# Latent attention: the place of the paired output product relative to the transpose of the preceding head, on the tensor, scalar and vector engines

A Trainium2 kernel in raw Bass, reviewed for correctness before it was run.

## The reference

~~~python
import numpy as np
import jax
import jax.numpy as jnp
def _softmax(x, axis=-1):
    return jax.nn.softmax(x, axis=axis)
def _gelu(x):
    return jax.nn.gelu(x, approximate=True)
def _silu(x):
    return jax.nn.silu(x)
def _sigmoid(x):
    return jax.nn.sigmoid(x)
def _layernorm(x, axis=-1, eps=1e-05):
    m = jnp.mean(x, axis=axis, keepdims=True)
    v = jnp.var(x, axis=axis, keepdims=True)
    return (x - m) / jnp.sqrt(v + eps)
def _scatter_add(tgt, idx, src, axis=0):
    return tgt.at[idx].add(src)
def _segment_sum(src, seg, n):
    return jax.ops.segment_sum(src, seg, n)
kernel_name = 'mk_macaron_d2_jaxref_r8_98b5f8'
def setup_inputs(seed: int=0):
    np.random.seed(seed)
    _w = jnp.asarray
    def _L0_attn_setup():
        import jax, jax.numpy as jnp
        import numpy as np
        B, S, HID = (2, 256, 256)
        NH, D_NOPE, D_ROPE, D_Q, D_V, LORA = (16, 128, 64, 192, 128, 64)
        SCALE = D_Q ** (-0.5)
        EPS = 1e-06
        def _rms_norm(x, weight, eps=EPS):
            xf = x.astype(jnp.float32)
            var = jnp.mean(xf * xf, axis=-1, keepdims=True)
            return (weight * (xf * jax.lax.rsqrt(var + eps))).astype(x.dtype)
        def _rotate_half(x):
            half = x.shape[-1] // 2
            return jnp.concatenate([-x[..., half:], x[..., :half]], axis=-1)
        key = jax.random.key(seed)
        ks = jax.random.split(key, 5)
        return {'hidden_states': jax.random.normal(ks[0], (B, S, HID), dtype=jnp.float32), 'Wq': jax.random.normal(ks[1], (NH * D_Q, HID), dtype=jnp.float32) * 0.02, 'Wkva': jax.random.normal(ks[2], (LORA + D_ROPE, HID), dtype=jnp.float32) * 0.02, 'kv_a_norm_weight': jnp.ones((LORA,), dtype=jnp.float32), 'Wkvb': jax.random.normal(ks[3], (NH * (D_NOPE + D_V), LORA), dtype=jnp.float32) * 0.02, 'Wo': jax.random.normal(ks[4], (HID, NH * D_V), dtype=jnp.float32) * 0.02, 'cos': jnp.ones((1, D_ROPE), dtype=jnp.float32), 'sin': jnp.zeros((1, D_ROPE), dtype=jnp.float32)}
    _L0_attn_in = _L0_attn_setup()
    def _L0_ffn_setup():
        import jax, jax.numpy as jnp
        import numpy as np
        def ternary_quantize(t, threshold, scale):
            return jnp.where(t > threshold, scale, jnp.where(t < -threshold, -scale, 0.0)).astype(t.dtype)
        key = jax.random.key(seed)
        k1, k2, k3 = jax.random.split(key, 3)
        B, S, D = (4, 512, 256)
        x = jax.random.normal(k1, (B, S, D), dtype=jnp.float32)
        weight = jax.random.normal(k2, (D, D), dtype=jnp.float32) * 0.02
        rram_variation = jax.random.normal(k3, (D, D), dtype=jnp.float32) * 0.05
        return {'x': x, 'weight': weight, 'rram_variation': rram_variation}
    _L0_ffn_in = _L0_ffn_setup()
    def _L1_attn_setup():
        import jax, jax.numpy as jnp
        import numpy as np
        key = jax.random.key(seed)
        ks = jax.random.split(key, 5)
        B, S, D = (1, 512, 256)
        H, Dh = (16, 128)
        scale = 1.0 / np.sqrt(D).astype(np.float32)
        return {'x': jax.random.normal(ks[0], (B, S, D), dtype=jnp.float32), 'W_K': jax.random.normal(ks[1], (H, Dh, D), dtype=jnp.float32) * scale, 'W_Q': jax.random.normal(ks[2], (H, Dh, D), dtype=jnp.float32) * scale, 'W_V': jax.random.normal(ks[3], (H, Dh, D), dtype=jnp.float32) * scale, 'W_O': jax.random.normal(ks[4], (D, H * Dh), dtype=jnp.float32) * scale}
    _L1_attn_in = _L1_attn_setup()
    def _L1_ffn_setup():
        import jax, jax.numpy as jnp
        import numpy as np
        NUM_EXPERTS = 128
        NUM_KEPT = 48
        TOP_K = 8
        HIDDEN = 256
        INTER = 96
        CAP = 96
        BATCH, SEQ = (2, 128)
        key = jax.random.key(seed)
        k1, k2, k3, k4 = jax.random.split(key, 4)
        hidden_states = jax.random.normal(k1, (BATCH, SEQ, HIDDEN), jnp.float32)
        gate_weight = jax.random.normal(k2, (NUM_EXPERTS, HIDDEN), jnp.float32) * 0.02
        gate_up_proj = jax.random.normal(k3, (NUM_KEPT, 2 * INTER, HIDDEN), jnp.float32) * 0.02
        down_proj = jax.random.normal(k4, (NUM_KEPT, HIDDEN, INTER), jnp.float32) * 0.02
        o2n = -np.ones(NUM_EXPERTS, np.int32)
        o2n[np.arange(NUM_KEPT) * 2] = np.arange(NUM_KEPT, dtype=np.int32)
        old_to_new = jnp.asarray(o2n)
        return {'hidden_states': hidden_states, 'gate_weight': gate_weight, 'gate_up_proj': gate_up_proj, 'down_proj': down_proj, 'old_to_new': old_to_new}
    _L1_ffn_in = _L1_ffn_setup()
    _d = {'L0_attn_hidden_states': _L0_attn_in['hidden_states'], 'L0_attn_Wq': _L0_attn_in['Wq'], 'L0_attn_Wkva': _L0_attn_in['Wkva'], 'L0_attn_kv_a_norm_weight': _L0_attn_in['kv_a_norm_weight'], 'L0_attn_Wkvb': _L0_attn_in['Wkvb'], 'L0_attn_Wo': _L0_attn_in['Wo'], 'L0_attn_cos': _L0_attn_in['cos'], 'L0_attn_sin': _L0_attn_in['sin'], 'L0_ffn_weight': _L0_ffn_in['weight'], 'L0_ffn_rram_variation': _L0_ffn_in['rram_variation'], 'L1_attn_W_K': _L1_attn_in['W_K'], 'L1_attn_W_Q': _L1_attn_in['W_Q'], 'L1_attn_W_V': _L1_attn_in['W_V'], 'L1_attn_W_O': _L1_attn_in['W_O'], 'L1_ffn_gate_weight': _L1_ffn_in['gate_weight'], 'L1_ffn_gate_up_proj': _L1_ffn_in['gate_up_proj'], 'L1_ffn_down_proj': _L1_ffn_in['down_proj'], 'L1_ffn_old_to_new': _L1_ffn_in['old_to_new']}
    _x0 = _d['L0_attn_hidden_states']
    _d['L0_attn_hidden_states'] = jax.random.normal(jax.random.fold_in(jax.random.key(seed), 1), (4, 512, 256), dtype=_x0.dtype)
    del _x0
    return _d
def reference(L0_attn_hidden_states, L0_attn_Wq, L0_attn_Wkva, L0_attn_kv_a_norm_weight, L0_attn_Wkvb, L0_attn_Wo, L0_attn_cos, L0_attn_sin, L0_ffn_weight, L0_ffn_rram_variation, L1_attn_W_K, L1_attn_W_Q, L1_attn_W_V, L1_attn_W_O, L1_ffn_gate_weight, L1_ffn_gate_up_proj, L1_ffn_down_proj, L1_ffn_old_to_new):
    def _L0_attn_ref(hidden_states, Wq, Wkva, kv_a_norm_weight, Wkvb, Wo, cos, sin):
        import jax, jax.numpy as jnp
        import numpy as np
        B, S, HID = (2, 256, 256)
        NH, D_NOPE, D_ROPE, D_Q, D_V, LORA = (16, 128, 64, 192, 128, 64)
        SCALE = D_Q ** (-0.5)
        EPS = 1e-06
        def _rms_norm(x, weight, eps=EPS):
            xf = x.astype(jnp.float32)
            var = jnp.mean(xf * xf, axis=-1, keepdims=True)
            return (weight * (xf * jax.lax.rsqrt(var + eps))).astype(x.dtype)
        def _rotate_half(x):
            half = x.shape[-1] // 2
            return jnp.concatenate([-x[..., half:], x[..., :half]], axis=-1)
        b, s, _ = hidden_states.shape
        q = (hidden_states @ Wq.T).reshape(b, s, NH, D_Q).transpose(0, 2, 1, 3)
        q_nope, q_pe = (q[..., :D_NOPE], q[..., D_NOPE:])
        ckv = hidden_states @ Wkva.T
        compressed_kv, k_pe = (ckv[..., :LORA], ckv[..., LORA:])
        k_pe = k_pe.reshape(b, s, 1, D_ROPE).transpose(0, 2, 1, 3)
        kv = _rms_norm(compressed_kv, kv_a_norm_weight) @ Wkvb.T
        kv = kv.reshape(b, s, NH, D_NOPE + D_V).transpose(0, 2, 1, 3)
        k_nope, v = (kv[..., :D_NOPE], kv[..., D_NOPE:])
        q_pe = q_pe * cos + _rotate_half(q_pe) * sin
        k_pe = k_pe * cos + _rotate_half(k_pe) * sin
        q_full = jnp.concatenate([q_nope, q_pe], axis=-1)
        k_full = jnp.concatenate([k_nope, jnp.broadcast_to(k_pe, (b, NH, s, D_ROPE))], axis=-1)
        scores = jnp.einsum('bhqd,bhkd->bhqk', q_full, k_full) * SCALE
        causal = jnp.tril(jnp.ones((s, s), dtype=bool))
        scores = jnp.where(causal, scores, jnp.finfo(scores.dtype).min)
        attn = jax.nn.softmax(scores.astype(jnp.float32), axis=-1).astype(v.dtype)
        out = jnp.einsum('bhqk,bhkd->bhqd', attn, v)
        out = out.transpose(0, 2, 1, 3).reshape(b, s, NH * D_V)
        return out @ Wo.T
    def _L0_ffn_ref(x, weight, rram_variation):
        import jax, jax.numpy as jnp
        import numpy as np
        def ternary_quantize(t, threshold, scale):
            return jnp.where(t > threshold, scale, jnp.where(t < -threshold, -scale, 0.0)).astype(t.dtype)
        TH_X, SC_X = (0.33, 0.5)
        TH_W, SC_W = (0.2, 0.6)
        x_q = ternary_quantize(x, TH_X, SC_X)
        w_q = ternary_quantize(weight, TH_W, SC_W)
        w_rram = w_q + rram_variation
        return jnp.einsum('bsd,od->bso', x_q, w_rram)
    def _L1_attn_ref(x, W_K, W_Q, W_V, W_O):
        import jax, jax.numpy as jnp
        import numpy as np
        b, pos, d_model = x.shape
        d_head = W_K.shape[1]
        k = jnp.einsum('ihd,bpd->biph', W_K, x)
        q = jnp.einsum('ihd,bpd->biph', W_Q, x)
        v = jnp.einsum('ihd,bpd->biph', W_V, x)
        scores = jnp.einsum('biph,biqh->biqp', k, q)
        mask = jnp.tril(jnp.ones((pos, pos), dtype=x.dtype))
        masked = scores * mask - jnp.float32(10000000000.0) * (1.0 - mask)
        attn = jax.nn.softmax(masked / jnp.sqrt(jnp.float32(d_head)), axis=-1)
        z = jnp.einsum('biqp,biph->biqh', attn, v)
        z_flat = jnp.transpose(z, (0, 2, 1, 3)).reshape(b, pos, -1)
        out = jnp.einsum('df,bqf->bqd', W_O, z_flat)
        return out
    def _L1_ffn_ref(hidden_states, gate_weight, gate_up_proj, down_proj, old_to_new):
        import jax, jax.numpy as jnp
        import numpy as np
        NUM_EXPERTS = 128
        NUM_KEPT = 48
        TOP_K = 8
        HIDDEN = 256
        INTER = 96
        CAP = 96
        BATCH, SEQ = (2, 128)
        B, S, H = hidden_states.shape
        x = hidden_states.reshape(-1, H)
        T = x.shape[0]
        logits = x @ gate_weight.T
        logits = jnp.where(old_to_new[None, :] == -1, -jnp.inf, logits)
        probs = jax.nn.softmax(logits.astype(jnp.float32), axis=-1).astype(logits.dtype)
        top_v, top_i = jax.lax.top_k(probs, TOP_K)
        top_v = top_v / jnp.sum(top_v, axis=-1, keepdims=True)
        sel_new = old_to_new[top_i]
        E = gate_up_proj.shape[0]
        flat_e = sel_new.reshape(-1)
        flat_w = top_v.reshape(-1)
        tok = jnp.repeat(jnp.arange(T), TOP_K)
        oh = (flat_e[:, None] == jnp.arange(E)[None, :]).astype(jnp.int32)
        pos = jnp.sum(jnp.cumsum(oh, axis=0) * oh, axis=-1) - 1
        valid = pos < CAP
        pos_c = jnp.where(valid, pos, CAP)
        xb = jnp.zeros((E, CAP + 1, H), x.dtype).at[flat_e, pos_c].set(x[tok])
        xb = xb[:, :CAP]
        gu = jnp.einsum('ech,eoh->eco', xb, gate_up_proj)
        g, u = jnp.split(gu, 2, axis=-1)
        h = jax.nn.silu(g) * u
        out = jnp.einsum('eci,ehi->ech', h, down_proj)
        y = out[flat_e, jnp.minimum(pos_c, CAP - 1)]
        w = flat_w * valid.astype(flat_w.dtype)
        final = jnp.zeros_like(x).at[tok].add(y * w[:, None])
        return final.reshape(B, S, H)
    x = L0_attn_hidden_states
    x = x + 0.5 * _L0_ffn_ref(_layernorm(x, axis=-1), L0_ffn_weight, L0_ffn_rram_variation)
    x = x + _L0_attn_ref(_layernorm(x, axis=-1), L0_attn_Wq, L0_attn_Wkva, L0_attn_kv_a_norm_weight, L0_attn_Wkvb, L0_attn_Wo, L0_attn_cos, L0_attn_sin)
    x = x + 0.5 * _L0_ffn_ref(_layernorm(x, axis=-1), L0_ffn_weight, L0_ffn_rram_variation)
    x = x + 0.5 * _L1_ffn_ref(_layernorm(x, axis=-1), L1_ffn_gate_weight, L1_ffn_gate_up_proj, L1_ffn_down_proj, L1_ffn_old_to_new)
    x = x + _L1_attn_ref(_layernorm(x, axis=-1), L1_attn_W_K, L1_attn_W_Q, L1_attn_W_V, L1_attn_W_O)
    x = x + 0.5 * _L1_ffn_ref(_layernorm(x, axis=-1), L1_ffn_gate_weight, L1_ffn_gate_up_proj, L1_ffn_down_proj, L1_ffn_old_to_new)
    return x
_drawn_inputs = setup_inputs
def setup_inputs(seed=0):
    import zlib
    import numpy as np
    out = dict(_drawn_inputs(seed))
    spreads = {'L0_attn_kv_a_norm_weight': (1.0, 0.6),
     'L0_attn_cos': (1.0, 0.6),
     'L0_attn_sin': (0.0, 0.8)}
    factors = {'L0_attn_Wq': 8.0,
     'L1_ffn_gate_weight': 8.0,
     'L1_ffn_gate_up_proj': 8.0,
     'L1_ffn_down_proj': 8.0}
    for name, (base, spread) in spreads.items():
        noise = np.random.default_rng([zlib.crc32(name.encode()), seed]).standard_normal(out[name].shape)
        drawn = base * np.exp(spread * noise) if base else spread * noise
        out[name] = jnp.asarray(drawn.astype(out[name].dtype))
    for name, factor in factors.items():
        out[name] = (out[name] * factor).astype(out[name].dtype)
    return out
~~~

## The kernel before

This version passed the check below.

Parts that the change does not touch are left out, as marked.

~~~python
from contextlib import ExitStack
import numpy as np
import concourse.bass as bass
from concourse import mybir
F32 = mybir.dt.float32
F16 = mybir.dt.float16
BF16 = mybir.dt.bfloat16
I32 = mybir.dt.int32
U32 = mybir.dt.uint32
ALU = mybir.AluOpType
ACT = mybir.ActivationFunctionType
X = mybir.AxisListType.X
P = 128
T, D = 2048, 256
NT = T // P
S, B = 512, 4
TPB = S // P
KD = D // P
H = 16
NOPE, ROPE, LORA, DV = 128, 64, 64, 128
E_OLD, E, INTER, CAP, TOPK = 128, 48, 96, 96, 8
SLOTS = E * CAP
W_SCALE = 1024.0
P_SCALE = 4096.0
O_SCALE = 16.0
FREE = 1
Q_AT = {3: 0, 2: 512, 0: 896, 1: 1024}
K_AT = {0: 0, 1: 512, 3: 896, 2: 1024}
CAUSAL = 1280
# ... lines 30 to 42 left out
def prepare(nc, d, G, sem, sb, ps):
# ... lines 44 to 48 left out
    ZR = 12
# ... lines 50 to 121 left out
def absorb(nc, d, G, sem, sb, ps):
# ... lines 123 to 127 left out
    HPB = 4
# ... lines 129 to 246 left out
def tiles(nc, d, G, sem, sb, ps, tag, ffn=False, latent=False, route=False):
    def s(name, used=True):
        return sem(f"{tag}_{name}") if used else None
    W = TPB * D
# ... lines 251 to 263 left out
    LN_CHAIN, FFN_CHAIN = 2, 2
    with ExitStack() as c, nc.Block(f"tiles_{tag}") as block:
# ... lines 266 to 284 left out
        if route:
# ... lines 286 to 301 left out
            CHAIN = 20
# ... lines 303 to 532 left out
def experts(nc, d, G, sem, sb, ps, tag):
    def s(name):
        return sem(f"{tag}_{name}")
    EC = 4
    NCH = E // EC
    SW = 256
# ... lines 539 to 542 left out
    CHAIN = 3
    with ExitStack() as c, nc.Block(f"experts_{tag}") as block:
# ... lines 545 to 574 left out
        LOADS = 16 * (EC + 2)
# ... lines 576 to 631 left out
                    dve.wait_ge(e_ready, n + 1)
                    ch.link(dve.tensor_scalar(e[:, :, :], e[:, :, :], 1.0, None, ALU.add))
                    ch.link(dve.reciprocal(e[:, :, :], e[:, :, :]))
                    ch.link(dve.tensor_tensor(e[:, :, :], gu_ps[0:INTER, :, 0:CAP], e[:, :, :], ALU.mult))
                    dve.tensor_tensor(hid[:, :, :], gu_ps[0:INTER, :, CAP:2 * CAP], e[:, :, :], ALU.mult).then_inc(h_ready, 1)
                    ch.end()
                    dve.wait_ge(y_mm, n + 1)
                    dve.wait_ge(stored[par], 16 * (it + 1))
                    dve.tensor_copy(ys[par][:, :, :], y_ps[0:CAP, :, :]).then_inc(y_ready, 1)
    NB = 4
    gathered = [s(f"gathered{i}") for i in range(NB)]
    cleared, combined, cchain = s("cleared"), s("combined"), s("combine_chain")
    with ExitStack() as c, nc.Block(f"combine_{tag}") as block:
        y = [sb(f"y{i}", [P, TOPK, D], F32, c) for i in range(NB)]
        @block.gpsimd
        def _(pool):
            pool.wait_ge(cleared, NB)
            for t in range(NT):
                if t >= NB:
                    pool.wait_ge(combined, t - NB + 1)
                for k in range(TOPK):
                    at = t * TOPK + k
                    pool.indirect_dma_start(
                        out=y[t % NB][:, k, :], out_offset=None, in_=d["scratch_b"],
                        in_offset=bass.IndirectOffsetOnAxis(ap=G["slot"][:, at:at + 1], axis=0),
                        bounds_check=SLOTS - 1, oob_is_err=False).then_inc(gathered[t % NB], 16)
        @block.vector
        def _(dve):
            for i in range(NB):
                dve.memset(y[i][:, :, :], 0.0).then_inc(cleared, 1)
            with dve.Fori(0, NT // NB) as it:
                for i in range(NB):
                    dve.wait_ge(gathered[i], 16 * TOPK * (it + 1))
                    at = (it * NB + i) * D
                    for k in range(TOPK):
                        xt = G["x"][:, dyn(at, D)]
                        ins = dve.scalar_tensor_tensor(xt, y[i][:, k, :], G["slot_w"][:, dyn((it * NB + i) * TOPK + k, 1)],
                                                       xt, ALU.mult, ALU.add)
                        if k < TOPK - 1:
                            ins.then_inc(cchain, 1)
                            dve.wait_ge(cchain, (it * NB + i) * (TOPK - 1) + k + 1)
                    ins.then_inc(combined, 1)
def load_l1(nc, d, G, sem, sb, ps, c):
    raw_in = [sem(f"raw_in{i}") for i in range(4)]
    high, low = sem("l1_high"), sem("l1_low")
    for n in ("w_q", "w_k", "w_v"):
        G[n] = sb(n, [P, KD, 2, H * P], F16, c)
    G["w_o"] = sb("w_o", [P, H, 2, D], F16, c)
    with ExitStack() as c1, nc.Block("load_l1") as block:
        raw = [sb(f"raw{i}", [P, 4096], F32, c1) for i in range(2)]
        src = [d[n].rearrange("(k p) q -> p k q", p=P) for n in ("wqT", "wkT", "wvT")]
        src.append(d["woT1"].rearrange("(h r) o -> r h o", r=P))
        shape = [(KD, H * P)] * 3 + [(H, D)]
        view = [raw[i % 2][:, :].rearrange("p (a b) -> p a b", a=shape[i][0]) for i in range(4)]
        parts = [G[n] for n in ("w_q", "w_k", "w_v", "w_o")]
        @block.sync
        def _(sp):
            for i in range(4):
                if i >= 2:
                    sp.wait_ge(low, i - 1)
                sp.dma_start(view[i], src[i]).then_inc(raw_in[i], 16)
        @block.scalar
        def _(act):
            for i in range(4):
                act.wait_ge(raw_in[i], 16)
                act.activation(parts[i][:, :, 0, :], view[i], ACT.Copy, scale=W_SCALE).then_inc(high, 1)
        @block.vector
        def _(dve):
            for i in range(4):
                dve.wait_ge(high, i + 1)
                dve.scalar_tensor_tensor(parts[i][:, :, 1, :], view[i], W_SCALE, parts[i][:, :, 0, :],
                                         ALU.mult, ALU.subtract).then_inc(low, 1)
def attention(nc, d, G, sem, sb, ps, tag, latent):
    def s(name):
        return sem(f"{tag}_{name}")
    NPROJ = 1 if latent else 3
    NO = H // 2 if latent else H
    scale = (NOPE + ROPE if latent else DV) ** -0.5
    proj_mm, proj_hi, proj_done = s("proj_mm"), s("proj_hi"), s("proj_done")
    s_mm, max_ready, exp_done, rinv_ready, p_ready = s("scores_mm"), s("max_ready"), s("exp_done"), s("rinv_ready"), s("p_ready")
    turned, t_hi, t_done = s("p_turned"), s("pT_hi"), s("pT_done")
    o_mm, o_hi, o_done, y_mm, y_done = s("o_mm"), s("o_hi"), s("o_done"), s("y_mm"), s("y_done")
    v_ready = s("v_ready") if latent else None
    hT = G["hT"]
    order = (3, 2, 0, 1)
    PIECES = 4
    HALVES = 2
    QUERY, KEYS, VALUES = range(3)
    def proj_count(b, h, which):
        if latent:
            return b * H + h
        if which == VALUES:
            return b * 3 * H + (2 * H + h if isinstance(h, int) and h >= H - 2 else h * 3 + 5)
        if which == KEYS:
            return b * 3 * H + (1 + h if isinstance(h, int) and h < 2 else h * 3 - 2)
        return b * 3 * H + h * 3
    with ExitStack() as c, nc.Block(f"attention_{tag}") as block:
        qT = [sb(f"qT{i}", [P, 2, S], F16, c) for i in range(2)]
        if latent:
            v = [sb("v_batch", [P, TPB, 2, LORA], F16, c)] * 2
        else:
            kTh = [sb(f"kTh{i}", [P, 2, S], F16, c) for i in range(2)]
            v = [sb(f"v{i}", [P, TPB, 2, P], F16, c) for i in range(2)]
        p = [sb(f"p{i}", [P, CAUSAL], F32, c) for i in range(2)]
        pT = [sb(f"pT{i}", [P, 2, CAUSAL], F16, c) for i in range(2)]
        nmax = [sb(f"nmax{i}", [P, TPB], F32, c) for i in range(2)]
        scaled = sb("scaled", [P, 2], F32, c)
        total = [sb(f"total{i}", [P, TPB], F32, c) for i in range(2)]
        rinv = [sb(f"rinv{i}", [P, TPB], F32, c) for i in range(2)]
        oT = sb("oT", [P, NO, 2, S], F16, c)
        s_ps = ps("s_ps", [P, 1536], F32, c)
        t_ps = ps("pt_ps", [P, 1536], F32, c)
        o_ps = ps("o_ps", [P, S], F32, c)
        a_ps = ps("a_ps", [P, S], F32, c)
        def heads(eng, step, finish, start):
            with eng.Fori(0, B) as b:
                start(b)
                step(b, 0, 0)
                step(b, 1, 1)
                with eng.Fori(2, H - 4, 2) as h:
                    step(b, h, 0)
                    step(b, h + 1, 1)
                for h in range(H - 4, H):
                    step(b, h, h % 2)
                finish(b)
        def inner(h):
            return not isinstance(h, int)
        def first(b, h, par, project):
            if not inner(h) and h == 0:
                project(b, 0, 0, QUERY)
                if latent:
                    project(b, 1, 1, QUERY)
                else:
                    project(b, 0, 0, KEYS)
                    project(b, 1, 1, KEYS)
        @block.tensor
        def _(pe):
            def project(b, h, par, which):
                pe.wait_ge(proj_done, FREE + proj_count(b, h, which))
                tok = dyn(b * S, S)
                if which != VALUES:
                    w = G["q_w"] if latent else (G["w_q"], G["w_k"])[which]
                    for k in range(KD):
                        for a, x in ((0, 0), (0, 1), (1, 0)):
                            last = pe.matmul(a_ps[:, :], w[:, k, a, dyn(h * P, P)], hT[:, k, x, tok],
                                             start=k + a + x == 0, stop=k * a == 1)
                else:
                    for j in range(TPB):
                        for k in range(KD):
                            for a, x in ((0, 0), (0, 1), (1, 0)):
                                last = pe.matmul(a_ps[:, j * P:(j + 1) * P], hT[:, k, a, dyn(b * S + j * P, P)],
                                                 G["w_v"][:, k, x, dyn(h * P, P)], start=k + a + x == 0, stop=k * a == 1)
                last.then_inc(proj_mm, 1)
            def scores(b, h, par):
                n = b * H + h
                last_made = KEYS if not latent and not inner(h) and h == 0 else QUERY
                pe.wait_ge(proj_done, FREE + proj_count(b, h, last_made) + 1)
                if not inner(h) and h == 0:
                    pe.wait_ge(y_done, FREE + b)
                for i, upto in zip(order, (1, 3, 3, 4)):
                    pe.wait_ge(exp_done, n * PIECES + upto)
                    cols = (i + 1) * P
                    here = s_ps[:, Q_AT[i]:Q_AT[i] + cols]
                    for e, (a, x) in enumerate(((0, 0), (0, 1), (1, 0))):
                        keys = G["kT"][:, x, dyn(b * S, cols)] if latent else kTh[par][:, x, 0:cols]
                        last = pe.matmul(here, qT[par][:, a, i * P:(i + 1) * P], keys, start=e == 0, stop=e == 2)
                        if e == 0:
                            pe.matmul(s_ps[:, Q_AT[i] + i * P:Q_AT[i] + cols], G["ident_b"][:, :], G["mask_b"][:, :],
                                      start=False, stop=False)
                    last.then_inc(s_mm, 1)
            def turn(b, h, par):
                n = b * H + h
                pe.wait_ge(p_ready, n * PIECES + PIECES)
                for half, tiles in enumerate(((0,), (1, 3, 2))):
                    pe.wait_ge(t_done, n * HALVES + half + 1)
                    for j in tiles:
                        for i in range(j, TPB):
                            at = K_AT[j] + (i - j) * P
                            last = pe.transpose(t_ps[:, at:at + P], p[par][:, Q_AT[i] + j * P:Q_AT[i] + (j + 1) * P],
                                                G["ident"][:, :])
                    last.then_inc(turned, 1)
            def outputs(b, h, pars):
                pe.wait_ge(t_done, (b * H + h) * HALVES + 2 * HALVES)
                if not latent:
                    pe.wait_ge(proj_done, FREE + proj_count(b, h, VALUES) + 1)
                pe.wait_ge(o_done, FREE + b * NO + ((h >> 1) if latent else h))
                rows = P // len(pars)
                for j in range(TPB):
                    for e, (a, x) in enumerate(((0, 0), (0, 1), (1, 0))):
                        for side, par in enumerate(pars):
                            last = pe.matmul(o_ps[side * rows:(side + 1) * rows, j * P:S], v[par][:, j, a, :],
                                             pT[par][:, x, K_AT[j]:K_AT[j] + (TPB - j) * P],
                                             start=j + e == 0, stop=j == TPB - 1 and e == 2)
                last.then_inc(o_mm, 1)
            def step(b, h, par):
                first(b, h, par, project)
                scores(b, h, par)
                if latent:
                    if inner(h) or h < H - 2:
                        project(b, h + 2, par, QUERY)
                    if par == 1 and (inner(h) or h >= 3):
                        outputs(b, h - 2, (0, 1))
                elif inner(h) or h >= 1:
                    project(b, h - 1, 1 - par, VALUES)
                if inner(h) or h >= 1:
                    turn(b, h - 1, 1 - par)
                if latent:
                    return
                if inner(h) or h < H - 1:
                    project(b, h + 1, 1 - par, QUERY)
                if inner(h) or h >= 2:
                    outputs(b, h - 2, (par,))
                if inner(h) or h < H - 2:
                    project(b, h + 2, par, KEYS)
            def finish(b):
                turn(b, H - 1, 1)
                if not latent:
                    project(b, H - 1, 1, VALUES)
                    outputs(b, H - 2, (0,))
                outputs(b, H - 1, (0, 1) if latent else (1,))
                pe.wait_ge(o_done, FREE + (b + 1) * NO)
                w = G["vo_w"] if latent else G["w_o"]
                for i in range(TPB):
                    for m in range(NO):
                        for a, x in ((0, 0), (0, 1), (1, 0)):
                            last = pe.matmul(s_ps[:, i * D:(i + 1) * D], oT[:, m, a, i * P:(i + 1) * P], w[:, m, x, :],
                                             start=m + a + x == 0, stop=m == NO - 1 and a == 1)
                last.then_inc(y_mm, 1)
            def start(b):
                if latent:
                    pe.wait_ge(v_ready, b + 1)
            for free in (proj_done, o_done, y_done):
                pe.sem_inc(free, FREE)
            pe.sem_inc(exp_done, PIECES)
            pe.sem_inc(t_done, HALVES)
            heads(pe, step, finish, start)
        def proj_out(par, which):
            if which == QUERY:
                return (lambda part: qT[par][:, part, :]), a_ps[:, :]
            if which == KEYS:
                return (lambda part: kTh[par][:, part, :]), a_ps[:, :]
            return (lambda part: v[par][:, :, part, :]), a_ps[:, :].rearrange("p (j d) -> p j d", j=TPB)
        def proj_scale(which):
            return (scale if which == QUERY else 1.0) / W_SCALE
        def o_part(at, part):
            return oT[:, at, part, :] if isinstance(at, int) else oT[:, dyn(at, 1), part, :].rearrange("p a c -> p (a c)")
        def step_of(project, scored, turn, inverse, outputs):
            def step(b, h, par):
                first(b, h, par, project)
                scored(b, h, par)
                if latent:
                    if inner(h) or h < H - 2:
                        project(b, h + 2, par, QUERY)
                    if par == 1 and (inner(h) or h >= 3):
                        outputs(b, h - 2)
                elif inner(h) or h >= 1:
                    project(b, h - 1, 1 - par, VALUES)
                inverse(b, h, par)
                if inner(h) or h >= 1:
                    turn(b, h - 1, 1 - par)
                if latent:
                    return
                if inner(h) or h < H - 1:
                    project(b, h + 1, 1 - par, QUERY)
                if inner(h) or h >= 2:
                    outputs(b, h - 2)
                if inner(h) or h < H - 2:
                    project(b, h + 2, par, KEYS)
            def finish(b):
                turn(b, H - 1, 1)
                if not latent:
                    project(b, H - 1, 1, VALUES)
                    outputs(b, H - 2)
                outputs(b, H - 1)
            return step, finish
        @block.scalar
        def _(act):
            def project(b, h, par, which):
                act.wait_ge(proj_mm, proj_count(b, h, which) + 1)
                to, src = proj_out(par, which)
                act.activation(to(0), src, ACT.Copy, scale=proj_scale(which)).then_inc(proj_hi, 1)
            def exps(b, h, par):
                for i, upto in zip(order, (1, 3, 3, 4)):
                    act.wait_ge(max_ready, (b * H + h) * PIECES + upto)
                    cols = (i + 1) * P
                    act.activation(p[par][:, Q_AT[i]:Q_AT[i] + cols], s_ps[:, Q_AT[i]:Q_AT[i] + cols], ACT.Exp,
                                   bias=nmax[par][:, i:i + 1], accum_out=total[par][:, i:i + 1]).then_inc(exp_done, 1)
            def turn(b, h, par):
                n = b * H + h
                for half, (lo, hi) in enumerate(((0, 512), (512, CAUSAL))):
                    act.wait_ge(turned, n * HALVES + half + 1)
                    act.activation(pT[par][:, 0, lo:hi], t_ps[:, lo:hi], ACT.Copy).then_inc(t_hi, 1)
            def outputs(b, h):
                at = (h >> 1) if latent else h
                act.wait_ge(o_mm, b * NO + at + 1)
                act.activation(o_part(at, 0), o_ps[:, :], ACT.Copy, scale=O_SCALE / P_SCALE).then_inc(o_hi, 1)
            def start(b):
                if latent:
                    act.wait_ge(y_mm, FREE + b)
                    act.activation(v[0][:, :, :, :], G["c"][:, dyn(b * TPB, TPB), :, 0:LORA], ACT.Copy).then_inc(v_ready, 1)
            act.sem_inc(y_mm, FREE)
            heads(act, *step_of(project, exps, turn, lambda b, h, par: None, outputs), start)
        @block.vector
        def _(dve):
            def project(b, h, par, which):
                dve.wait_ge(proj_hi, proj_count(b, h, which) + 1)
                to, src = proj_out(par, which)
                dve.scalar_tensor_tensor(to(1), src, proj_scale(which), to(0), ALU.mult, ALU.subtract).then_inc(proj_done, 1)
            def maxima(b, h, par):
                n = b * H + h
                for i, upto in zip(order, (1, 3, 3, 4)):
                    dve.wait_ge(s_mm, n * PIECES + upto)
                    dve.tensor_reduce(nmax[par][:, i:i + 1], s_ps[:, Q_AT[i]:Q_AT[i] + (i + 1) * P], X, ALU.max,
                                      negate=True).then_inc(max_ready, 1)
            def inverse(b, h, par):
                dve.wait_ge(exp_done, (b * H + h) * PIECES + 2 * PIECES)
                dve.reciprocal(rinv[par][:, :], total[par][:, :]).then_inc(rinv_ready, 1)
            def turn(b, h, par):
                n = b * H + h
                for half, (lo, hi) in enumerate(((0, 512), (512, CAUSAL))):
                    dve.wait_ge(t_hi, n * HALVES + half + 1)
                    dve.tensor_tensor(pT[par][:, 1, lo:hi], t_ps[:, lo:hi], pT[par][:, 0, lo:hi],
                                      ALU.subtract).then_inc(t_done, 1)
            def outputs(b, h):
                at = (h >> 1) if latent else h
                dve.wait_ge(o_hi, b * NO + at + 1)
                dve.scalar_tensor_tensor(o_part(at, 1), o_ps[:, :], O_SCALE / P_SCALE, o_part(at, 0), ALU.mult,
                                         ALU.subtract).then_inc(o_done, 1)
            step, last_outputs = step_of(project, maxima, turn, inverse, outputs)
            def finish(b):
                last_outputs(b)
                dve.wait_ge(y_mm, FREE + b + 1)
                dve.scalar_tensor_tensor(G["x"][:, dyn(b * TPB * D, TPB * D)], s_ps[:, 0:TPB * D], 1 / (W_SCALE * O_SCALE),
                                         G["x"][:, dyn(b * TPB * D, TPB * D)], ALU.mult, ALU.add).then_inc(y_done, 1)
            heads(dve, step, finish, lambda b: None)
        @block.gpsimd
        def _(pool):
            def step(b, h, par):
                pool.wait_ge(rinv_ready, b * H + h + 1)
                pool.tensor_tensor(scaled[:, par:par + 1], rinv[par][:, 0:1], rinv[par][:, 0:1], ALU.add)
                for i in order:
                    part = p[par][:, Q_AT[i]:Q_AT[i] + (i + 1) * P]
                    pool.tensor_scalar(part, part, rinv[par][:, i:i + 1], P_SCALE, ALU.mult, ALU.mult).then_inc(p_ready, 1)
            heads(pool, step, lambda b: None, lambda b: None)
def build(nc, d, out, until=99):
    ctx = ExitStack()
    with ctx:
        held = []
        def sem(name):
            held.append(nc.alloc_semaphore(name=name))
            return held[-1]
        def renew_semaphores():
            nc.clear_and_free_semaphores(held)
            held.clear()
            nc.all_engine_barrier()
        taken = set(d)
        def fresh(name):
            while name in taken:
                name += "_"
            taken.add(name)
            return name
        def sb(name, shape, dt=F32, c=ctx):
            return c.enter_context(nc.sbuf_tensor(fresh(name), shape, dt))
        def ps(name, shape, dt=F32, c=ctx):
            return c.enter_context(nc.psum_tensor(fresh(name), shape, dt))
        G = {"spare": sb("spare", [P, 1])}
        G["x"] = sb("x", [P, NT * D])
        G["ident"] = sb("ident", [P, P])
        G["ident_h"] = sb("ident_h", [P, P], F16)
        G["ident_b"] = sb("ident_b", [P, P], BF16)
        G["mask_b"] = sb("mask_b", [P, P], BF16)
        G["ffn_w"] = sb("ffn_w", [P, KD, 3, D], BF16)
        G["gate"] = sb("gate", [P, KD, 2, E], F16)
        G["absent"] = sb("absent", [P, E])
        G["tri_b"] = sb("tri_b", [P, P], BF16)
        G["ones_b"] = sb("ones_b", [P, P], BF16)
        G["hT"] = sb("hT", [P, KD, 2, T], F16)
        G["slot"] = sb("slot", [P, NT * TOPK], U32)
        G["slot_w"] = sb("slot_w", [P, NT * TOPK])
        prepare(nc, d, G, sem, sb, ps)
        if until > 1:
            with ExitStack() as c0:
                G["kT"] = sb("kT", [P, 2, T], F16, c0)
                G["c"] = sb("c_nat", [P, NT, 2, P], F16, c0)
                G["q_w"] = sb("q_w", [P, KD, 2, H * P], F16, c0)
                G["vo_w"] = sb("vo_w", [P, H // 2, 2, D], F16, c0)
                G["kv_w"] = sb("kv_w", [P, KD, 2, P], F16, c0)
                G["c_norm"] = sb("c_norm", [P, LORA], F32, c0)
                absorb(nc, d, G, sem, sb, ps)
                tiles(nc, d, G, sem, sb, ps, "a", ffn=True, latent=True)
                if until > 2:
                    attention(nc, d, G, sem, sb, ps, "l0", latent=True)
        if until > 3:
            tiles(nc, d, G, sem, sb, ps, "b", ffn=True, route=True)
        for rnd in range(2):
            if until > 4 + 2 * rnd:
                experts(nc, d, G, sem, sb, ps, f"m{rnd}")
            if rnd == 0 and until > 5:
                renew_semaphores()
                with ExitStack() as c1:
                    load_l1(nc, d, G, sem, sb, ps, c1)
                    tiles(nc, d, G, sem, sb, ps, "c")
                    attention(nc, d, G, sem, sb, ps, "l1", latent=False)
                tiles(nc, d, G, sem, sb, ps, "d", route=True)
        stored = sem("stored")
        with nc.Block("store") as block:
            @block.sync
            def _(sp):
                sp.dma_start(out.rearrange("(t p) d -> p t d", p=P), G["x"][:, :].rearrange("p (t d) -> p t d", d=D)).then_inc(stored, 16)
                sp.wait_ge(stored, 16)
kernel_until = 99
def kernel(**inputs):
    import numpy as _np
    import concourse.bacc as _bacc
    from concourse.bass_utils import run_bass_kernel_spmd as _run
    a = {k: _np.asarray(v) for k, v in inputs.items()}
    wq = a["L0_attn_Wq"]
    heads = wq.reshape(H, NOPE + ROPE, D)
    def turned(name):
        w = a[name]
        return w.reshape(-1, w.shape[-1]).T
    arrays = {
        "x": a["L0_attn_hidden_states"].reshape(T, D),
        "wq": wq,
        "wpeT": heads[:, NOPE:].transpose(2, 0, 1).reshape(D, H * ROPE),
        "kvaT": a["L0_attn_Wkva"][:LORA].T,
        "kpe_w": a["L0_attn_Wkva"][LORA:],
        "c_norm": _np.broadcast_to(a["L0_attn_kv_a_norm_weight"], (P, LORA)),
        "kvb": a["L0_attn_Wkvb"],
        "woT": turned("L0_attn_Wo"),
        "cos": a["L0_attn_cos"],
        "sin": a["L0_attn_sin"],
        "ffn_wT": turned("L0_ffn_weight"),
        "rramT": turned("L0_ffn_rram_variation"),
        "wkT": turned("L1_attn_W_K"),
        "wqT": turned("L1_attn_W_Q"),
        "wvT": turned("L1_attn_W_V"),
        "woT1": turned("L1_attn_W_O"),
        "gate_w": a["L1_ffn_gate_weight"],
        "gupT": a["L1_ffn_gate_up_proj"].transpose(0, 2, 1),
        "downT": a["L1_ffn_down_proj"].transpose(0, 2, 1),
        "o2n": a["L1_ffn_old_to_new"].reshape(E_OLD, 1),
    }
    arrays = {k: _np.ascontiguousarray(v) for k, v in arrays.items()}
    nc = _bacc.Bacc("TRN2", target_bir_lowering=False, num_devices=1)
    d = {k: nc.dram_tensor(k, v.shape, mybir.dt.from_np(v.dtype), kind="ExternalInput").ap() for k, v in arrays.items()}
    for name in ("scratch_a", "scratch_b"):
        d[name] = nc.dram_tensor(name, (SLOTS, D), F32).ap()
    out = nc.dram_tensor("out", (T, D), F32, kind="ExternalOutput").ap()
    build(nc, d, out, kernel_until)
    r = _run(nc, [arrays], core_ids=[0])
    return r.results[0]["out"].reshape(B, S, D)
~~~

## The change

In the latent attention, the output product of a finished pair of heads moves from before to after the `turn` of the preceding head within a step. The tensor engine then issues the transposes earlier, so the scalar and vector engines can split the transposed probabilities while the output matmuls run. The scalar and vector engines take the same new order through `step_of`, and the order now matches the one the non-latent path already uses.

~~~diff
--- before.py
+++ after.py
@@ -828,15 +828,15 @@
                 scores(b, h, par)
                 if latent:
                     if inner(h) or h < H - 2:
                         project(b, h + 2, par, QUERY)
-                    if par == 1 and (inner(h) or h >= 3):
-                        outputs(b, h - 2, (0, 1))
                 elif inner(h) or h >= 1:
                     project(b, h - 1, 1 - par, VALUES)
                 if inner(h) or h >= 1:
                     turn(b, h - 1, 1 - par)
                 if latent:
+                    if par == 1 and (inner(h) or h >= 3):
+                        outputs(b, h - 2, (0, 1))
                     return
                 if inner(h) or h < H - 1:
                     project(b, h + 1, 1 - par, QUERY)
                 if inner(h) or h >= 2:
@@ -881,16 +881,16 @@
                 scored(b, h, par)
                 if latent:
                     if inner(h) or h < H - 2:
                         project(b, h + 2, par, QUERY)
-                    if par == 1 and (inner(h) or h >= 3):
-                        outputs(b, h - 2)
                 elif inner(h) or h >= 1:
                     project(b, h - 1, 1 - par, VALUES)
                 inverse(b, h, par)
                 if inner(h) or h >= 1:
                     turn(b, h - 1, 1 - par)
                 if latent:
+                    if par == 1 and (inner(h) or h >= 3):
+                        outputs(b, h - 2)
                     return
                 if inner(h) or h < H - 1:
                     project(b, h + 1, 1 - par, QUERY)
                 if inner(h) or h >= 2:
~~~

## The check

The check is the build for the chip, then a run in the instruction-level simulator with its race detector on. The run must end, and the outputs must be finite and agree with the reference within bounds. The ways it can end:

A. it passes
B. a data race: two accesses to the same memory (SBUF, PSUM or DRAM) that nothing orders, a PSUM bank conflict among them
C. a semaphore race: a wait that different increments can meet, or an increment or clear that is not ordered with a wait and can change what the wait sees
D. deadlock or hang: instructions wait on each other for ever, whether the build finds the cycle, the simulator stops, or the run times out
E. NaN or inf turns up in an output or on the way
F. wrong values: finite, but they differ from the reference by more than the check allows
G. a read of memory that was never written or still holds another tile's data, or an access out of bounds
H. the build refuses the kernel: no space, an operand or instruction that the hardware rules do not allow, or a check of the builder such as low-precision accumulation
I. the chip stops the program with an error

## The review, before the run

**What moved.** Three streams change: the tensor engine's `step`, and the scalar and vector streams through `step_of`. All three now run `turn(b, h - 1, 1 - par)` before the output stage of the pair that ends at head `h - 2`. GpSimd is untouched.

**pT, the riskiest buffer.** There are two buffers, `pT = [... for i in range(2)]`, one per head parity.
- `turn` writes them: ScalarE fills part 0 and VectorE fills part 1.
- The tensor engine reads them in `outputs`. The latent call passes `(0, 1)`, so one output stage reads both buffers.

Take b = 0, h = 3, par = 1.
- `outputs(b, 1, (0, 1))` needs head 0 in `pT[0]` and head 1 in `pT[1]`.
- `turn(b, 2, 0)` writes head 2 into `pT[0]`.

In the old order the PE issued the output matmuls first and the transposes after them. ScalarE's write waits on `act.wait_ge(turned, n * HALVES + half + 1)`, and `turned` comes from a later PE instruction. The old reads were therefore finished before the overwrite.

In the new order `turned` is raised before the output matmuls are issued. For n = 2 ScalarE passes `turned >= 5` and writes `pT[0][:, 0, 0:512]`. It then passes `turned >= 6` and writes columns 512 to 1280. VectorE follows each half through `t_hi`.

Next, whether the PE waits for those writes. `t_done` starts at HALVES = 2, then reaches 4 after head 0, 6 after head 1 and 8 after head 2.
- `outputs` waits for `(b * H + h) * HALVES + 2 * HALVES` with h = 1, which is 6.
- The second half of `turn` for head 2 already waited for `n * HALVES + half + 1` = 6, so the new `outputs` wait adds nothing.
- The `o_done` wait is `FREE + 0`, already met.

The PE therefore goes straight from its transposes to matmuls that read `pT[par][:, x, K_AT[j]:...]` for par = 0. At that time ScalarE and VectorE are free to write the same columns. No semaphore orders the two in either direction. The Trainium skill, "Trainium Architecture — The Big Picture", says the engines run independently and meet only at semaphores.

This recurs at every odd h from 3 to 15, in each batch. Waiting for 8 instead would remove the race but multiply head 2's probabilities where head 0's belong. With two buffers the moved order has no correct wait.

**The non-latent order is no precedent.** There `outputs(b, h - 2, (par,))` reads only `pT[par]` while `turn(b, h - 1, 1 - par)` fills the other buffer. That path is unchanged and safe.

**pT[1].** Its next writer is `turn(b, h, 1)` in the following step, issued by the PE after the moved `outputs`. Safe.

**finish.** `turn(15, 1)` comes first, then `outputs(15, (0, 1))` waits for the full `t_done` count. `pT[0]` holds head 14, and nothing overwrites it before that read. Safe.

**Deadlock.** The three engines share one new order. `turn` waits on `p_ready`, `turned`, `t_hi` and `t_done`, none of which needs the delayed output stage. `o_mm`, `o_hi` and `o_done` still follow PE, ScalarE, VectorE. No cycle.

**Semaphore counts.** Every increment and its total per batch is unchanged; only program order moves. Apart from the starting credits that the tensor engine adds to `t_done` and `o_done`, each semaphore touched keeps one producing stream. Safe.

**o_ps, oT, t_ps, a_ps.** `o_ps` is still freed by `o_done` and `t_ps` by `t_done` per half. `a_ps` keeps its projection order. Safe.

**Build, shapes, numerics.** No shape, dtype, operand or allocation changes. All bytes of `pT` that are read were written earlier. Any wrong operand would be finite.

**Least trust:** `outputs(b, h - 2, (0, 1))` placed after `turn(b, h - 1, 1 - par)` on the PE, because `pT[0]` is rewritten with nothing holding the writers back. The race detector should report `pT[0]` before values are compared.

Chances: A 2%, B 90%, C 1%, D 1%, E 0.5%, F 5%, G 0.3%, H 0.1%, I 0.1%.

Forecast: B

## The result

The version failed with a data race.

~~~text
RaceCondition: Single-core race (core 0)
WRITE(pT0) without proper synchronization with prior op READ(pT0) which is PE instruction #509, but this WRITE is only synchronized with PE instructions through #498.
Prior Instruction I-1377 :  PE Matmult out=[dt.float32@o_ps_set:[[512, 64], [1, 512]]] in=[dt.float16@pT0_set:[[2560, 128], [1, 512]], dt.float16@v_batch_set+64:[[512, 128], [1, 64]]] start_tensor_calc=False stop_tensor_calc=False tile_size=(128, 64) tile_position=(0, 0) 
Current Instruction I-1995 : ACT Activation wait:S[l0_p_turned]>=R[Activation_tmp_1992] out=[dt.float16@pT0_set:[[2560, 128], [1, 512]]] in=[dt.float32@pt_ps_set:[[1536, 128], [1, 512]], 0, 1, 0] func=ActivationFunctionType.Copy  update:S[l0_pT_hi]++1
~~~

## The repair

A later version passed the same check. Against the failing version:

~~~diff
--- before.py
+++ after.py
@@ -729,19 +729,19 @@
         qT = [sb(f"qT{i}", [P, 2, S], F16, c) for i in range(2)]
         if latent:
             v = [sb("v_batch", [P, TPB, 2, LORA], F16, c)] * 2
         else:
             kTh = [sb(f"kTh{i}", [P, 2, S], F16, c) for i in range(2)]
             v = [sb(f"v{i}", [P, TPB, 2, P], F16, c) for i in range(2)]
         p = [sb(f"p{i}", [P, CAUSAL], F32, c) for i in range(2)]
         pT = [sb(f"pT{i}", [P, 2, CAUSAL], F16, c) for i in range(2)]
         nmax = [sb(f"nmax{i}", [P, TPB], F32, c) for i in range(2)]
-        scaled = sb("scaled", [P, 2], F32, c)
+        minus_one = sb("minus_one", [P, 1], F32, c)
         total = [sb(f"total{i}", [P, TPB], F32, c) for i in range(2)]
         rinv = [sb(f"rinv{i}", [P, TPB], F32, c) for i in range(2)]
         oT = sb("oT", [P, NO, 2, S], F16, c)
         s_ps = ps("s_ps", [P, 1536], F32, c)
         t_ps = ps("pt_ps", [P, 1536], F32, c)
         o_ps = ps("o_ps", [P, S], F32, c)
         a_ps = ps("a_ps", [P, S], F32, c)
         def heads(eng, step, finish, start):
             with eng.Fori(0, B) as b:
@@ -823,25 +823,25 @@
                                              pT[par][:, x, K_AT[j]:K_AT[j] + (TPB - j) * P],
                                              start=j + e == 0, stop=j == TPB - 1 and e == 2)
                 last.then_inc(o_mm, 1)
             def step(b, h, par):
                 first(b, h, par, project)
                 scores(b, h, par)
                 if latent:
                     if inner(h) or h < H - 2:
                         project(b, h + 2, par, QUERY)
+                    if par == 1 and (inner(h) or h >= 3):
+                        outputs(b, h - 2, (0, 1))
                 elif inner(h) or h >= 1:
                     project(b, h - 1, 1 - par, VALUES)
                 if inner(h) or h >= 1:
                     turn(b, h - 1, 1 - par)
                 if latent:
-                    if par == 1 and (inner(h) or h >= 3):
-                        outputs(b, h - 2, (0, 1))
                     return
                 if inner(h) or h < H - 1:
                     project(b, h + 1, 1 - par, QUERY)
                 if inner(h) or h >= 2:
                     outputs(b, h - 2, (par,))
                 if inner(h) or h < H - 2:
                     project(b, h + 2, par, KEYS)
             def finish(b):
                 turn(b, H - 1, 1)
@@ -869,33 +869,32 @@
             if which == QUERY:
                 return (lambda part: qT[par][:, part, :]), a_ps[:, :]
             if which == KEYS:
                 return (lambda part: kTh[par][:, part, :]), a_ps[:, :]
             return (lambda part: v[par][:, :, part, :]), a_ps[:, :].rearrange("p (j d) -> p j d", j=TPB)
         def proj_scale(which):
             return (scale if which == QUERY else 1.0) / W_SCALE
         def o_part(at, part):
             return oT[:, at, part, :] if isinstance(at, int) else oT[:, dyn(at, 1), part, :].rearrange("p a c -> p (a c)")
-        def step_of(project, scored, turn, inverse, outputs):
+        def step_of(project, scored, turn, outputs):
             def step(b, h, par):
                 first(b, h, par, project)
                 scored(b, h, par)
                 if latent:
                     if inner(h) or h < H - 2:
                         project(b, h + 2, par, QUERY)
+                    if par == 1 and (inner(h) or h >= 3):
+                        outputs(b, h - 2)
                 elif inner(h) or h >= 1:
                     project(b, h - 1, 1 - par, VALUES)
-                inverse(b, h, par)
                 if inner(h) or h >= 1:
                     turn(b, h - 1, 1 - par)
                 if latent:
-                    if par == 1 and (inner(h) or h >= 3):
-                        outputs(b, h - 2)
                     return
                 if inner(h) or h < H - 1:
                     project(b, h + 1, 1 - par, QUERY)
                 if inner(h) or h >= 2:
                     outputs(b, h - 2)
                 if inner(h) or h < H - 2:
                     project(b, h + 2, par, KEYS)
             def finish(b):
                 turn(b, H - 1, 1)
@@ -914,70 +913,73 @@
                 for i, upto in zip(order, (1, 3, 3, 4)):
                     act.wait_ge(max_ready, (b * H + h) * PIECES + upto)
                     cols = (i + 1) * P
                     act.activation(p[par][:, Q_AT[i]:Q_AT[i] + cols], s_ps[:, Q_AT[i]:Q_AT[i] + cols], ACT.Exp,
                                    bias=nmax[par][:, i:i + 1], accum_out=total[par][:, i:i + 1]).then_inc(exp_done, 1)
             def turn(b, h, par):
                 n = b * H + h
                 for half, (lo, hi) in enumerate(((0, 512), (512, CAUSAL))):
                     act.wait_ge(turned, n * HALVES + half + 1)
-                    act.activation(pT[par][:, 0, lo:hi], t_ps[:, lo:hi], ACT.Copy).then_inc(t_hi, 1)
+                    act.activation(pT[par][:, 0, lo:hi], t_ps[:, lo:hi], ACT.Copy, scale=P_SCALE).then_inc(t_hi, 1)
             def outputs(b, h):
                 at = (h >> 1) if latent else h
                 act.wait_ge(o_mm, b * NO + at + 1)
                 act.activation(o_part(at, 0), o_ps[:, :], ACT.Copy, scale=O_SCALE / P_SCALE).then_inc(o_hi, 1)
             def start(b):
                 if latent:
                     act.wait_ge(y_mm, FREE + b)
                     act.activation(v[0][:, :, :, :], G["c"][:, dyn(b * TPB, TPB), :, 0:LORA], ACT.Copy).then_inc(v_ready, 1)
             act.sem_inc(y_mm, FREE)
-            heads(act, *step_of(project, exps, turn, lambda b, h, par: None, outputs), start)
+            heads(act, *step_of(project, exps, turn, outputs), start)
         @block.vector
         def _(dve):
             def project(b, h, par, which):
                 dve.wait_ge(proj_hi, proj_count(b, h, which) + 1)
                 to, src = proj_out(par, which)
                 dve.scalar_tensor_tensor(to(1), src, proj_scale(which), to(0), ALU.mult, ALU.subtract).then_inc(proj_done, 1)
             def maxima(b, h, par):
                 n = b * H + h
                 for i, upto in zip(order, (1, 3, 3, 4)):
                     dve.wait_ge(s_mm, n * PIECES + upto)
                     dve.tensor_reduce(nmax[par][:, i:i + 1], s_ps[:, Q_AT[i]:Q_AT[i] + (i + 1) * P], X, ALU.max,
                                       negate=True).then_inc(max_ready, 1)
-            def inverse(b, h, par):
-                dve.wait_ge(exp_done, (b * H + h) * PIECES + 2 * PIECES)
-                dve.reciprocal(rinv[par][:, :], total[par][:, :]).then_inc(rinv_ready, 1)
             def turn(b, h, par):
                 n = b * H + h
                 for half, (lo, hi) in enumerate(((0, 512), (512, CAUSAL))):
                     dve.wait_ge(t_hi, n * HALVES + half + 1)
-                    dve.tensor_tensor(pT[par][:, 1, lo:hi], t_ps[:, lo:hi], pT[par][:, 0, lo:hi],
-                                      ALU.subtract).then_inc(t_done, 1)
+                    dve.scalar_tensor_tensor(pT[par][:, 1, lo:hi], t_ps[:, lo:hi], P_SCALE, pT[par][:, 0, lo:hi],
+                                             ALU.mult, ALU.subtract).then_inc(t_done, 1)
             def outputs(b, h):
                 at = (h >> 1) if latent else h
                 dve.wait_ge(o_hi, b * NO + at + 1)
                 dve.scalar_tensor_tensor(o_part(at, 1), o_ps[:, :], O_SCALE / P_SCALE, o_part(at, 0), ALU.mult,
                                          ALU.subtract).then_inc(o_done, 1)
-            step, last_outputs = step_of(project, maxima, turn, inverse, outputs)
+            step, last_outputs = step_of(project, maxima, turn, outputs)
             def finish(b):
                 last_outputs(b)
                 dve.wait_ge(y_mm, FREE + b + 1)
                 dve.scalar_tensor_tensor(G["x"][:, dyn(b * TPB * D, TPB * D)], s_ps[:, 0:TPB * D], 1 / (W_SCALE * O_SCALE),
                                          G["x"][:, dyn(b * TPB * D, TPB * D)], ALU.mult, ALU.add).then_inc(y_done, 1)
             heads(dve, step, finish, lambda b: None)
         @block.gpsimd
         def _(pool):
             def step(b, h, par):
-                pool.wait_ge(rinv_ready, b * H + h + 1)
-                pool.tensor_tensor(scaled[:, par:par + 1], rinv[par][:, 0:1], rinv[par][:, 0:1], ALU.add)
-                for i in order:
+                n = b * H + h
+                for at, i in enumerate(order):
+                    pool.wait_ge(exp_done, n * PIECES + PIECES + at + 1)
+                    pool.tensor_tensor(rinv[par][:, i:i + 1], total[par][:, i:i + 1], minus_one[:, :],
+                                       ALU.pow).then_inc(rinv_ready, 1)
                     part = p[par][:, Q_AT[i]:Q_AT[i] + (i + 1) * P]
-                    pool.tensor_scalar(part, part, rinv[par][:, i:i + 1], P_SCALE, ALU.mult, ALU.mult).then_inc(p_ready, 1)
+                    pool.wait_ge(rinv_ready, n * PIECES + at + 2)
+                    pool.tensor_tensor(part, part, rinv[par][:, i:i + 1].to_broadcast([P, (i + 1) * P]),
+                                       ALU.mult).then_inc(p_ready, 1)
+            pool.memset(minus_one[:, :], -1.0).then_inc(rinv_ready, 1)
+            pool.wait_ge(rinv_ready, 1)
             heads(pool, step, lambda b: None, lambda b: None)
 def build(nc, d, out, until=99):
     ctx = ExitStack()
     with ctx:
         held = []
         def sem(name):
             held.append(nc.alloc_semaphore(name=name))
             return held[-1]
         def renew_semaphores():
~~~

## Which parts matter

Each of these was run through the same check:

- only the part of the repair at lines 885 to 892 (from `elif inner(h) or h >= 1:`) of the failing version: deadlocked ("DeadlockException: Deadlock detected! / simulate(): machine quiescent with 12 timeline(s) still parked — deadlock: /   core 0 I-1912: parked on SemWait { wait: SyncWait { sync_type: semaphore, id: 159, ant_name: Some("l0_p_turned"), wait_mode: sem_ge_reg, wait_value: None, wait_reg: Some("Activation_tmp_1909") }, receive_overhead_ns: 8 }")
- the repair without its part at lines 946 to 954 (from `def inverse(b, h, par):`) of the failing version: gave wrong values ("output 0 (4, 512, 256): relative error 4.693e-01 (under 2e-2 is asked for); farthest at (1, 78, 50): 2.0843114852905273 for 17.101696014404297")

## Why

**The lines.** In the latent path the PE's `step` now runs `turn(b, h - 1, 1 - par)` before `outputs(b, h - 2, (0, 1))`. The output stage reads both `pT` buffers. At an odd step from 3 on, `turn` refills `pT[0]`, which still holds the older head of the pair.

**Order of events.**
1. The PE issues the four transposes of half 0, and the last raises `turned`.
2. The PE issues the six transposes of half 1. It then goes on to the output matmuls, whose `t_done` wait is already met by half 1's wait.
3. ScalarE passes `act.wait_ge(turned, n * HALVES + half + 1)` for half 0 and writes `pT[par][:, 0, 0:512]`. Its own `outputs`, which waits on `o_mm`, now comes after this write.

So the write is ordered after the transposes of half 0, and nothing orders it after this pair's output matmuls, which read the buffer.

**The message fits.**
- The write is `pT0`, part 0, 512 columns: half 0.
- The read is 512 columns of `pT0` part 0 with `v_batch_set+64`, `start_tensor_calc=False` and tile position (0, 0). That is j = 0, e = 2 (a = 1, x = 0), side 0.
- In `outputs` this is the fifth matmul: two sides for e = 0, two for e = 1, then this one.
- If the numbers count only transposes and matmuls, #498 is the last transpose of half 0, #499 to #504 are half 1, and #509 is that fifth matmul.

The message does not say which head or batch this was.

**What cures it.** The repair puts `outputs` back before `turn` in the PE's `step` and in `step_of`.
- On the PE, `turned` now comes from a transpose issued after the output matmuls.
- On ScalarE, `act.wait_ge(o_mm, b * NO + at + 1)` now precedes the write. VectorE follows through `o_hi` and `t_hi`.

This is a cure: the reads finish before the overwrite is allowed. The two moves are the whole change, and undoing both gives the version before, which passed.

By the code, either move alone should also be enough. A PE-only repair orders the write through `turned`. A `step_of`-only repair that keeps the `inverse` call orders it through `o_mm`. Neither was run.

**What is unrelated.** The rest moves the normalisation:
- `inverse` goes away.
- GpSimd uses `ALU.pow` with `minus_one`.
- `P_SCALE` moves into the two `turn` functions of ScalarE and VectorE.

The version before passed without any of it.

**The runs of parts.** Lines 885 to 892 alone restore the order in `step_of`, but they also delete the call `inverse(b, h, par)`, the only place where `rinv_ready` was raised.
- Holder: VectorE's `step(b, 0)` lacks that call.
- Waiters, in code order: GpSimd's `step(b, 0)` begins with `pool.wait_ge(rinv_ready, b * H + h + 1)`, ahead of every `p_ready`. The PE's `turn(b, 0)`, in step 1, waits on `p_ready` ahead of the transposes. ScalarE's `turn(b, 0)`, in step 1, waits on `turned`.

GpSimd waits for VectorE, the PE for GpSimd and ScalarE for the PE. The printed wait on `l0_p_turned` agrees. This run therefore says nothing about whether that move alone removes the race.

The repair without lines 946 to 954 had both moves and reached the comparison of values with no race reported. Its error has its own cause. ScalarE's high part is scaled by 4096 while VectorE still subtracts it from unscaled `t_ps`, so high plus low, before the low part is rounded to fp16, is t where 4096·t is needed. That part is needed only to match the new scale.

## On a chip

Yes, harm is possible: the PE could multiply the newer head's probabilities where the older head's belong, giving finite wrong values that depend on timing. This rests on the code, which has no wait between the two, and on the Trainium skill, "Trainium Architecture — The Big Picture", which calls unsynchronised access to shared memory a real hazard. No chip run is shown, and the message names the read as the prior operation, so the simulated order at that point was the harmless one.

## The review in hindsight

The review was right. The deciding step was to count `t_done` for the pair ending at head 1: the wait for 6 was already met by `turn`, and `turned` was raised before the output matmuls were issued. It also saw that the non-latent path reads only `pT[par]` and so was no precedent.

This sentence is wrong: "With two buffers the moved order has no correct wait." It tried only a higher `t_done` on the PE. ScalarE's `turn` could instead wait on `o_mm` of the pair before refilling `pT[0]`. The PE's output matmuls do not need that refill, so by the code this makes no cycle (not run).

The account of the old order is also incomplete. It credits only `turned`, while ScalarE's earlier `outputs`, with its wait on `o_mm`, protected the buffer as well.

## What to carry to other kernels

When a stage moves past another on several engines, list each buffer the moved stage reads and find the waits that hold back the next write, the writing engine's earlier waits included; where the writer is another engine than the reader, as here, they must lead back to an increment raised once the last read has completed. The order that is safe for a stage reading a single half of a double buffer is no evidence for a stage that reads both halves; check its waits afresh. A wait that served another stage may be the only thing holding back a later write by the same engine. When part of a repair is tried alone, check that it does not also delete a semaphore's only increment, because the deadlock that follows says nothing about the original fault.
